# A change to a kernel

A Trainium2 kernel in Tile for eight cores. Each change is traced through the code before it is run; then its result is given, and at the end why.

## The inputs

From the reference program:

~~~python
kernel_name = 'mk_seq_preln_d2_jaxref_r8_ab8d63'
~~~

The reference program's inputs, by name, type and shape, before any split over the cores:

~~~text
L0_attn_x: bfloat16 [1, 1024, 256]
L0_attn_Wq: bfloat16 [256, 256]
L0_attn_Wk: bfloat16 [256, 256]
L0_attn_Wv: bfloat16 [256, 256]
L0_attn_Wo: bfloat16 [256, 256]
L0_ffn_w_gate_up: bfloat16 [2048, 256]
L0_ffn_w_down: bfloat16 [256, 1024]
L1_attn_wq: bfloat16 [256, 2048]
L1_attn_wk: bfloat16 [256, 512]
L1_attn_wv: bfloat16 [256, 512]
L1_attn_wo: bfloat16 [2048, 256]
L1_ffn_w_fc: bfloat16 [1024, 256]
L1_ffn_w_proj: bfloat16 [256, 1024]
~~~

## The kernel

This version passes the check below.

~~~python
from contextlib import ExitStack
import numpy as np
import ml_dtypes
from concourse import mybir
import concourse.bass as bass
ACT = mybir.ActivationFunctionType
ALU = mybir.AluOpType
AX = mybir.AxisListType
BF = mybir.dt.bfloat16
F32 = mybir.dt.float32
G = [list(range(8))]
ALL = ("core_a", "core_b", "hbm")
def input_shard_spec():
    return {
        "L0_attn_x": (None, ALL, None),
        "L0_ffn_w_gate_up": (ALL, None),
        "L0_ffn_w_down": (None, ALL),
        "L1_attn_wq": (None, ALL),
        "L1_attn_wk": (None, ALL),
        "L1_attn_wv": (None, ALL),
        "L1_ffn_w_fc": (ALL, None),
        "L1_ffn_w_proj": (None, ALL),
    }
def _bf(a):
    return np.ascontiguousarray(np.asarray(a, np.float32).astype(ml_dtypes.bfloat16))
def _tables():
    t = np.arange(1024, dtype=np.float32)
    fr = (np.float32(10000.0) ** (-np.arange(0, 64, 2, dtype=np.float32) / np.float32(64))).astype(np.float32)
    th = np.outer(fr, t).astype(np.float32)
    cos, sin = np.cos(th), np.sin(th)
    cosT = np.concatenate([cos] * 4, 0)
    sinT = np.concatenate([-sin, sin, -sin, sin], 0)
    kT = np.concatenate([cos, cos, -sin, sin], 0)
    return cosT, sinT, kT
def kernel(tc, ins, outs):
    nc = tc.nc
    out = outs[0]
    V, S, P, T, SP = nc.vector, nc.scalar, nc.gpsimd, nc.tensor, nc.sync
    E = mybir.EngineType
    cos_np, sin_np, ktab_np = _tables()
    tabs_d = nc.inline_tensor(_bf(np.stack([cos_np, sin_np, ktab_np], 1)), name="ropetab")
    consts_np = np.zeros((128, 384), np.float32)
    consts_np[:, 0:128] = np.eye(128)
    consts_np[:, 128:256] = np.triu(np.ones((128, 128)))
    pp = np.arange(128) % 64
    consts_np[:, 256:384] = pp[:, None] == pp[None, :]
    consts_d = nc.inline_tensor(_bf(consts_np), name="constsb")
    with tc.sbuf_pool(name="w", bufs=1) as wp, tc.sbuf_pool(name="rot", bufs=3) as rp, \
         tc.psum_pool(name="psS", bufs=2) as pS, tc.psum_pool(name="psB", bufs=2) as pB, \
         tc.psum_pool(name="psO", bufs=2) as pO, \
         tc.manual_schedule(engines={E.PE, E.Activation, E.DVE, E.Pool, E.SP}), ExitStack() as stack:
        def psS():
            return pS.tile([128, 1024], F32, name="s", tag="s")
        def psB(cols=512, dt=F32):
            return pB.tile([128, cols], dt, name="b", tag="b")
        def psO(cols=512, dt=F32):
            return pO.tile([128, cols], dt, name="o", tag="o")
        def sb(shape, nm, dt=BF):
            return wp.tile(shape, dt, name=nm)
        xs = sb([128, 256], "xs")
        cst = sb([128, 384], "cst")
        wgu, wdn = sb([128, 2, 256], "wgu"), sb([128, 2, 128], "wdn")
        wfc, wpj = sb([128, 256], "wfc"), sb([128, 2, 128], "wpj")
        wq0, wk0, wv0, wo0 = (sb([128, 2, 256], n) for n in ("wq0", "wk0", "wv0", "wo0"))
        wq1, wk1, wv1 = sb([128, 2, 256], "wq1"), sb([128, 2, 64], "wk1"), sb([128, 2, 64], "wv1")
        tabs, wo1 = sb([128, 3, 1024], "tabs"), sb([128, 16, 257], "wo1")
        r2 = lambda n: ins[n].rearrange("(t p) f -> p t f", p=128)
        ident, tri, sel = cst[:, 0:128], cst[:, 128:256], cst[:, 256:384]
        xall, w0a = sb([128, 8, 256], "xall"), sb([128, 8, 772], "w0a")
        xT, w1a = sb([128, 8, 2, 128], "xT"), sb([128, 8, 512], "w1a")
        oT, oa = sb([128, 8, 256], "oT"), sb([128, 8, 256], "oa")
        oka, okb = sb([128, 8, 2], "oka"), sb([128, 2], "okb")
        oT2, oa2 = sb([128, 8, 256], "oT2"), sb([128, 8, 256], "oa2")
        SP.dma_start(out=xs[:], in_=ins["L0_attn_x"][0])
        SP.dma_start(out=cst[:], in_=consts_d[:, :])
        SP.dma_start(out=wgu[:], in_=r2("L0_ffn_w_gate_up"))
        SP.dma_start(out=wdn[:], in_=r2("L0_ffn_w_down"))
        SP.dma_start(out=wfc[:], in_=ins["L1_ffn_w_fc"][:, :])
        SP.dma_start(out=wpj[:], in_=r2("L1_ffn_w_proj"))
        SP.dma_start(out=wk0[:], in_=r2("L0_attn_Wk"))
        SP.dma_start(out=wq0[:], in_=r2("L0_attn_Wq"))
        S.preload_act_table_set("natural_log_exp_and_others")
        e5, e6 = sb([128, 1], "e5", F32), sb([128, 1], "e6", F32)
        onesf = sb([128, 128], "onesf", F32)
        clc = sb([128, 2], "clc", F32)
        CL = float((128.0 - 1e-6) / 128.0)
        junk = sb([128, 512], "junk")
        vS = sb([128, 8, 65], "vS")
        V.memset(junk[:], 0.25)
        V.memset(e5[:], 1e-5)
        V.memset(e6[:], 1e-6)
        V.memset(onesf[:], 1.0)
        V.memset(clc[:, 0:1], CL)
        V.memset(clc[:, 1:2], -CL)
        def warm(n, mk=psS):
            d = mk()
            for _ in range(n):
                T.matmul(d[:, 0:512], lhsT=junk[:, 0:128], rhs=junk[:], start=True, stop=True)
        def stats(src, nm):
            st = sb([128, 6], "st" + nm, F32)
            mv = sb([128, 2], "mv" + nm, F32)
            V.bn_stats(st[:], src)
            V.bn_aggr(mv[:], st[:])
            return mv
        def rstd(var, eps, nm):
            rs = sb([128, 1], "rs" + nm, F32)
            S.activation(rs[:], var, ACT.Ln, bias=eps[:])
            S.activation(rs[:], rs[:], ACT.Exp, scale=-0.5)
            return rs
        def norm(src, nm, eps, want=False):
            mv = stats(src, nm)
            rs = rstd(mv[:, 1:2], eps, nm)
            y = sb([128, 256], "y" + nm)
            V.tensor_scalar(y[:], src, mv[:, 0:1], rs[:], ALU.subtract, ALU.mult)
            return (y, mv) if want else y
        def transp2(src, mk):
            pt = mk(256, BF)
            for i in range(2):
                T.transpose(pt[:, i * 128:(i + 1) * 128], src[:, i * 128:(i + 1) * 128], ident)
            return pt
        two = lambda ap: ap.rearrange("p (n f) -> p n f", n=2)
        warm(7)
        xn = norm(xs[:], "1", e5)
        w0m = sb([128, 772], "w0m")
        gs = sb([128, 2], "gs", F32)
        pw = psB(768, BF)
        for o in range(2):
            for k in range(2):
                T.transpose(pw[:, k * 256 + o * 128:k * 256 + o * 128 + 128], wgu[:, o, k * 128:(k + 1) * 128], ident)
        for k in range(2):
            T.transpose(pw[:, 512 + k * 128:640 + k * 128], wdn[:, k, :], ident)
        S.copy(w0m[:, 0:768], pw[:])
        V.tensor_reduce(gs[:, 0:1], wfc[:], axis=AX.X, op=ALU.add, apply_absolute_value=True)
        V.tensor_reduce(gs[:, 1:2], wpj[:], axis=AX.XY, op=ALU.add, apply_absolute_value=True)
        V.tensor_copy(w0m[:, 768:770], gs[:])
        V.tensor_tensor(w0m[:, 770:772], gs[:], w0m[:, 768:770], ALU.subtract)
        cc = stack.enter_context(tc.collective(replica_groups=G, shared_outs=[xall[:], w0a[:], xT[:], w1a[:], oT[:], oa[:], oka[:], oT2[:], oa2[:]], sems=9))
        sx, sw0, sxT, sw1, soT, soa, sok, soT2, soa2 = cc.sems
        def send(dst, src, sem, repeat):
            return cc.remote_dma_broadcast_einops(dst, src, remote_sem=sem, repeat=repeat)
        n1 = send(xall[:], xn[:], sx, "R p f -> S p R f")
        n2 = send(w0a[:], w0m[:], sw0, "R p f -> S p R f")
        P.memset(vS[:], 1.0)
        onesb, mh = sb([128, 128], "onesb"), sb([128, 1], "mh", F32)
        P.memset(onesb[:], 1.0)
        P.memset(mh[:], -0.5)
        P.memset(okb[:], 1.0)
        cc.wait_inc(sx, n1, acquire=[xall[:]])
        V.memset(wv0[:, 0, 0:1], 0.0)
        SP.dma_start(out=wv0[:], in_=r2("L0_attn_Wv"))
        SP.dma_start(out=wo0[:], in_=r2("L0_attn_Wo"))
        pt = transp2(xn[:], psO)
        xnT = sb([128, 2, 128], "xnT")
        S.copy(xnT[:], two(pt[:]))
        pw2 = psB(512, BF)
        for k in range(2):
            T.transpose(pw2[:, k * 128:(k + 1) * 128], wfc[:, k * 128:(k + 1) * 128], ident)
            T.transpose(pw2[:, 256 + k * 128:384 + k * 128], wpj[:, k, :], ident)
        wT1 = sb([128, 512], "wT1")
        S.copy(wT1[:], pw2[:])
        warm(6)
        Gh, Gl, Th, Tl = (sb([128, 2, 256], n) for n in ("Gh", "Gl", "Th", "Tl"))
        for m in range(2):
            g_ = psB(256)
            for r in range(8):
                T.matmul(g_[:], lhsT=xall[:, r, m * 128:(m + 1) * 128], rhs=xall[:, r, :], start=r == 0, stop=r == 7)
            S.copy(Gh[:, m, :], g_[:])
            V.tensor_tensor(Gl[:, m, :], g_[:], Gh[:, m, :], ALU.subtract)
        sc0 = float(1.0 / np.sqrt(8.0))
        warm(1)
        ts = [psO(256), psO(256)]
        n = 0
        for src in (Gh, Gl):
            for k in range(2):
                for m in range(2):
                    T.matmul(ts[m][:], lhsT=src[:, k, m * 128:(m + 1) * 128], rhs=wk0[:, k, :], start=n == 0, stop=n == 3)
                n += 1
        for m in range(2):
            S.activation(Th[:, m, :], ts[m][:], ACT.Copy, scale=-sc0)
            V.scalar_tensor_tensor(Tl[:, m, :], ts[m][:], -sc0, Th[:, m, :], ALU.mult, ALU.subtract)
        warm(1)
        ss = [psB(256), psB(256)]
        n = 0
        for src in (Th, Tl):
            for k in range(2):
                for m in range(2):
                    T.matmul(ss[m][:], lhsT=wq0[:, k, m * 128:(m + 1) * 128], rhs=src[:, k, :], start=n == 0, stop=n == 3)
                n += 1
        pv = psO(256)
        for f in range(2):
            for k in range(2):
                T.matmul(pv[:, f * 128:(f + 1) * 128], lhsT=wv0[:, k, f * 128:(f + 1) * 128], rhs=xnT[:, k, :], start=k == 0, stop=k == 1)
        vT = sb([128, 2, 128], "vT")
        A, wos, B = (sb([128, 2, 256], n) for n in ("A", "wos", "B"))
        mn, sm, rsm = (sb([128, 2], n, F32) for n in ("mn", "sm", "rsm"))
        for m in range(2):
            V.tensor_reduce(mn[:, m:m + 1], ss[m][:], axis=AX.X, op=ALU.min)
        for m in range(2):
            S.activation(A[:, m, :], ss[m][:], ACT.Exp, bias=mn[:, m:m + 1], scale=-1.0, accum_out=sm[:, m:m + 1])
        S.copy(vT[:], two(pv[:]))
        for m in range(2):
            V.reciprocal(rsm[:, m:m + 1], sm[:, m:m + 1])
            V.tensor_scalar(wos[:, m, :], wo0[:, m, :], rsm[:, m:m + 1], None, ALU.mult)
        warm(4)
        bs = [psB(256), psB(256)]
        for k in range(2):
            for m in range(2):
                T.matmul(bs[m][:], lhsT=A[:, k, m * 128:(m + 1) * 128], rhs=wos[:, k, :], start=k == 0, stop=k == 1)
        S.copy(B[:, 0, :], bs[0][:])
        V.tensor_copy(B[:, 1, :], bs[1][:])
        warm(1)
        p_ = psO(256)
        for k in range(2):
            T.matmul(p_[:], lhsT=vT[:, k, :], rhs=B[:, k, :], start=k == 0, stop=k == 1)
        x1 = sb([128, 256], "x1", F32)
        V.tensor_tensor(x1[:], p_[:], xs[:], ALU.add)
        SP.dma_start(out=wq1[:], in_=r2("L1_attn_wq"))
        SP.dma_start(out=wk1[:], in_=r2("L1_attn_wk"))
        SP.dma_start(out=wv1[:], in_=r2("L1_attn_wv"))
        SP.dma_start(out=tabs[:], in_=tabs_d[:, :, :])
        SP.dma_start(out=wo1[:, :, 0:256], in_=r2("L1_attn_wo"))
        cc.wait_inc(sw0, n2, acquire=[w0a[:]])
        gsum, gam, thr, nthr = (sb([128, 2], n, F32) for n in ("gsum", "gam", "thr", "nthr"))
        x1n = norm(x1[:], "2", e5)
        S.preload_act_table_set("silu_and_others")
        warm(8)
        pt = transp2(x1n[:], psO)
        x1T = sb([128, 2, 128], "x1T")
        V.tensor_copy(x1T[:], two(pt[:]))
        V.tensor_reduce(gsum[:], w0a[:, :, 768:772].rearrange("p r (h t) -> p t r h", h=2), axis=AX.XY, op=ALU.add)
        t3_ = [psS(), psS()]
        gb = [t[:, 0:256] for t in t3_] + [psB(256)[:], psO(256)[:]]
        ub = [t[:, 512:768] for t in t3_] + [psB(256)[:], psO(256)[:]]
        def gu(dst, t, j):
            for k in range(2):
                T.matmul(dst[:, j * 128:(j + 1) * 128], lhsT=w0a[:, t // 2, k * 256 + (t % 2) * 128:k * 256 + (t % 2) * 128 + 128],
                         rhs=x1T[:, k, :], start=k == 0, stop=k == 1)
        sg, h0 = sb([128, 1024], "sg"), sb([128, 1024], "h0")
        for hf in range(4):
            for j in range(2):
                gu(gb[hf], 2 * hf + j, j)
            for j in range(2):
                gu(ub[hf], 8 + 2 * hf + j, j)
            sl = slice(hf * 256, hf * 256 + 256)
            S.activation(sg[:, sl], gb[hf], ACT.Silu)
            V.tensor_tensor(h0[:, sl], ub[hf], sg[:, sl], ALU.mult)
        S.preload_act_table_set("natural_log_exp_and_others")
        pg = psB(2)
        T.matmul(pg[:], lhsT=onesf[:], rhs=gsum[:], start=True, stop=True)
        p_ = psS()[:, 0:256]
        for i in range(8):
            T.matmul(p_, lhsT=h0[:, i * 128:(i + 1) * 128], rhs=w0a[:, i, 512:768], start=i == 0, stop=i == 7)
        V.tensor_scalar(gam[:], pg[:], 1.0 / (1024 * 256), None, ALU.mult)
        V.tensor_scalar(thr[:], gam[:], 1e-6, 0.5, ALU.add, ALU.mult)
        gi2 = sb([128, 2], "gi2", F32)
        V.tensor_tensor(gi2[:], gam[:], gam[:], ALU.mult)
        V.reciprocal(gi2[:], gi2[:])
        V.tensor_scalar(nthr[:], thr[:], -1.0, None, ALU.mult)
        x2 = sb([128, 256], "x2", F32)
        V.tensor_tensor(x2[:], p_, x1[:], ALU.add)
        x2n, mv3 = norm(x2[:], "3", e5, True)
        warm(8)
        pt = transp2(x2n[:], psO)
        x2T = sb([128, 2, 128], "x2T")
        V.tensor_copy(x2T[:], two(pt[:]))
        warm(9)
        w1m, lt = sb([128, 512], "w1m"), sb([128, 512], "lt")
        for i in range(2):
            sl = slice(i * 256, i * 256 + 256)
            V.tensor_scalar(lt[:, sl], wT1[:, sl], nthr[:, i:i + 1], None, ALU.is_lt)
            V.scalar_tensor_tensor(w1m[:, sl], wT1[:, sl], thr[:, i:i + 1], lt[:, sl], ALU.is_gt, ALU.subtract)
        wqs = sb([128, 2, 4, 2, 32], "wqs")
        wqv = wq1[:].rearrange("p k (h a j) -> p k h a j", h=4, a=2)
        wkd = sb([128, 2, 2, 64], "wkd")
        for k in range(2):
            for a in range(2):
                P.tensor_copy(wqs[:, k, :, a, :], wqv[:, k, :, 1 - a, :])
        P.tensor_copy(wkd[:, :, 0], wk1[:])
        for a in range(2):
            P.tensor_copy(wkd[:, :, 1, a * 32:a * 32 + 32], wk1[:, :, (1 - a) * 32:(1 - a) * 32 + 32])
        f1, f2 = sb([128, 16, 128], "f1", F32), sb([128, 16, 64], "f2", F32)
        P.tensor_tensor(f1[:], wo1[:, :, 0:128], wo1[:, :, 128:256], ALU.add)
        P.tensor_tensor(f2[:], f1[:, :, 0:64], f1[:, :, 64:128], ALU.add)
        n3 = send(xT[:], x2T[:], sxT, "R p k f -> S p R k f")
        n4 = send(w1a[:], w1m[:], sw1, "R p f -> S p R f")
        cc.wait_inc(sxT, n3, acquire=[xT[:]])
        x2c = sb([128, 256], "x2c", F32)
        ws = sb([128, 16], "ws", F32)
        qT = sb([128, 4, 2, 256], "qT")
        kT = sb([128, 1024], "kT")
        aT = sb([128, 8, 2, 128], "aT")
        wq_f = [wq1[:].rearrange("p k (m f) -> p k m f", m=2), wqs[:].rearrange("p k (m h) a j -> p k m (h a j)", m=2)]
        def kmm(dst, c):
            for k in range(2):
                T.matmul(dst, lhsT=wkd[:, k].rearrange("p a f -> p (a f)"), rhs=xT[:, 2 * c:2 * c + 2, k, :], start=k == 0, stop=k == 1)
        t3 = {}
        def kmul(src, c):
            t3[c] = rp.tile([128, 256], BF, name="t3", tag="t3", bufs=4)
            V.tensor_tensor(t3[c][:], src, tabs[:, 2, c * 256:(c + 1) * 256], ALU.mult)
        def kfin(c, copy):
            kd = psB(256)
            T.matmul(kd[:], lhsT=sel, rhs=t3[c][:], start=True, stop=True)
            copy(kT[:, c * 256:(c + 1) * 256], kd[:])
        tq = {}
        def qmm(dst, c, v):
            for m in range(2):
                for k in range(2):
                    T.matmul(dst[:, m * 256:(m + 1) * 256], lhsT=wq_f[v][:, k, m, :], rhs=xT[:, 2 * c:2 * c + 2, k, :], start=k == 0, stop=k == 1)
        def qmul(src, c, v):
            tq[v] = rp.tile([128, 2, 256], BF, name=f"t{v}", tag=f"t{v}")
            V.tensor_tensor(tq[v][:], two(src), tabs[:, v, c * 256:(c + 1) * 256].unsqueeze(1).to_broadcast([128, 2, 256]), ALU.mult)
        qc, qw = {}, {}
        def qproj(c):
            q_ = psB()
            qmm(q_[:], c, 0)
            qc[c], qw[c] = (rp.tile([128, 2, 256], BF, name=n, tag=n) for n in ("qc", "qw"))
            V.tensor_copy(qc[c][:], two(q_[:]))
            for g in range(2):
                for a in range(2):
                    p0, p1 = 64 * g + 32 * a, 64 * g + 32 * (1 - a)
                    SP.dma_start(out=qw[c][p0:p0 + 32], in_=qc[c][p1:p1 + 32])
        def qrope(c, add):
            t = [rp.tile([128, 2, 256], BF, name=f"t{v}", tag=f"t{v}") for v in range(2)]
            for v, src in enumerate((qc[c], qw[c])):
                V.tensor_tensor(t[v][:], src[:], tabs[:, v, c * 256:(c + 1) * 256].unsqueeze(1).to_broadcast([128, 2, 256]), ALU.mult)
            add.tensor_tensor(qT[:, c], t[0][:], t[1][:], ALU.add)
        def vmm(v_):
            for r in range(8):
                for k in range(2):
                    T.matmul(v_[:, r * 64:(r + 1) * 64], lhsT=xT[:, r, k, :], rhs=wv1[:, k, :], start=k == 0, stop=k == 1)
        sc1 = 0.125
        both = (0, 1)
        steps = []
        for c in (3, 1, 0):
            steps += [(c, kt, both) for kt in range(2 * c + 1)] + [(c, 2 * c + 1, (1,))]
        steps += [(2, 4, both), (2, 5, (1,))] + [(2, kt, both) for kt in range(3)] + [(2, 3, (0,)), (2, 3, (1,))]
        left = {j: j + 1 for j in range(8)}
        o_t = {}
        def scores(n):
            c, kt, jjs = steps[n]
            sl = slice(128 * jjs[0], 128 * jjs[-1] + 128)
            sp = psS()
            s4 = sp[:].rearrange("p (g m f) -> p g m f", g=2, m=2)
            for g in range(2):
                T.matmul(s4[:, g, :, sl], lhsT=kT[64 * g:64 * g + 64, kt * 128:(kt + 1) * 128],
                         rhs=qT[64 * g:64 * g + 64, c, :, sl], start=True, stop=True)
            pt = rp.tile([128, 2, 2, 256], BF, name="pt", tag="pt", bufs=5)
            S.activation(pt[:, :, :, sl], s4[:, :, :, sl], ACT.Exp, scale=sc1)
            return pt
        def mask(n, pt):
            c, kt, jjs = steps[n]
            if kt >= 2 * c:
                q0 = 128 * (kt - 2 * c)
                dg = pt[:, :, :, q0:q0 + 128].rearrange("p g m f -> p (g m) f")
                V.tensor_tensor(dg, dg, tri.unsqueeze(1).to_broadcast([128, 4, 128]), ALU.mult)
        pend = []
        def flush():
            while pend:
                j, an = pend.pop(0)
                tp = psB(256, BF)
                for m in range(2):
                    T.transpose(tp[:, m * 128:(m + 1) * 128], an[:, 128 * m:128 * m + 128], ident)
                V.tensor_copy(aT[:, j], two(tp[:]))
        def pvmm(n, pt):
            c, kt, jjs = steps[n]
            for jj in reversed(jjs):
                j = 2 * c + jj
                first = left[j] == j + 1
                left[j] -= 1
                if first:
                    o_t[j] = psO(260)
                o3 = o_t[j][:].rearrange("p (h f) -> p h f", h=4)
                for g in range(2):
                    for m in range(2):
                        T.matmul(o3[:, 2 * m + g, :], lhsT=pt[:, g, m, jj * 128:jj * 128 + 128], rhs=vS[:, kt, :],
                                 start=first and g == 0 and m == 0, stop=left[j] == 0, skip_group_check=True)
                if left[j] == 0:
                    rec = rp.tile([128, 4], F32, name="rec", tag="rec")
                    V.reciprocal(rec[:], o3[:, :, 64])
                    an = rp.tile([128, 256], BF, name="an", tag="an")
                    V.tensor_tensor(an[:].rearrange("p (h f) -> p h f", h=4), o3[:, :, 0:64], rec[:].unsqueeze(2).to_broadcast([128, 4, 64]), ALU.mult)
                    pend.append((j, an))
        sqk, sqq = sb([128, 1024], "sqk"), sb([128, 4, 2, 256], "sqq")
        nmx, okv, okf = sb([128, 2], "nmx"), sb([1, 4], "okv", F32), sb([1, 1], "okf", mybir.dt.int32)
        def sq_k():
            P.tensor_tensor(sqk[:], kT[:], kT[:], ALU.mult)
        def sq_q(c):
            P.tensor_tensor(sqq[:, c], qT[:, c], qT[:, c], ALU.mult)
        def norms():
            pn = psB(16)
            for i in range(8):
                for m in range(2):
                    T.matmul(pn[:, i:i + 1], lhsT=sqq[:, i // 2, m, 128 * (i % 2):128 * (i % 2) + 128], rhs=onesb[:, 0:1], start=m == 0, stop=m == 1)
            for i in range(8):
                T.matmul(pn[:, 8 + i:9 + i], lhsT=sqk[:, 128 * i:128 * i + 128], rhs=onesb[:, 0:1], start=True, stop=True)
            V.tensor_reduce(nmx[:], pn[:].rearrange("p (a b) -> p a b", a=2), axis=AX.X, op=ALU.max)
        def bound():
            pb = psB(256, BF)
            for i in range(2):
                T.transpose(pb[0:1, 128 * i:128 * i + 128], nmx[:, i:i + 1], ident)
            V.tensor_reduce(okv[:, 0:2], pb[0:1].rearrange("p (a b) -> p a b", a=2), axis=AX.X, op=ALU.max)
            V.tensor_tensor(okv[:, 2:3], okv[:, 0:1], okv[:, 1:2], ALU.mult)
            V.tensor_scalar(okb[0:1, 0:1], okv[:, 2:3], float(2 * (8 * 60.0) ** 2), None, ALU.is_le)
        def safe_attention():
            ptr = psB(128, BF)
            T.transpose(ptr[:], tri, ident)
            negm = sb([128, 128], "negm", F32)
            V.tensor_scalar(negm[:], ptr[:], 1.0, 1e30, ALU.subtract, ALU.mult)
            fmx, fex, fpt = sb([128, 2], "fmx", F32), sb([128, 1024], "fex"), sb([128, 1024], "fpt")
            frc, fan = sb([128, 4], "frc", F32), sb([128, 256], "fan")
            S.preload_act_table_set("natural_log_exp_and_others")
            for j in range(8):
                w = 128 * (j + 1)
                o = psO(260)
                o3 = o[:].rearrange("p (h f) -> p h f", h=4)
                for h in range(4):
                    m, g = h // 2, h % 2
                    sp = psS()
                    for a in range(0, w, 512):
                        b = min(w, a + 512)
                        T.matmul(sp[:, a:b], lhsT=qT[64 * g:64 * g + 64, j // 2, m, 128 * (j % 2):128 * (j % 2) + 128],
                                 rhs=kT[64 * g:64 * g + 64, a:b], start=True, stop=True)
                    V.tensor_tensor(sp[:, w - 128:w], sp[:, w - 128:w], negm[:], ALU.add)
                    V.tensor_reduce(fmx[:, 0:1], sp[:, 0:w], axis=AX.X, op=ALU.max)
                    V.tensor_scalar(fmx[:, 1:2], fmx[:, 0:1], -sc1, None, ALU.mult)
                    S.activation(fex[:, 0:w], sp[:, 0:w], ACT.Exp, bias=fmx[:, 1:2], scale=sc1)
                    pb = psB(1024, BF)
                    for kt in range(j + 1):
                        T.transpose(pb[:, 128 * kt:128 * kt + 128], fex[:, 128 * kt:128 * kt + 128], ident)
                    V.tensor_copy(fpt[:, 0:w], pb[:, 0:w])
                    for kt in range(j + 1):
                        T.matmul(o3[:, h, :], lhsT=fpt[:, 128 * kt:128 * kt + 128], rhs=vS[:, kt, :],
                                 start=h == 0 and kt == 0, stop=h == 3 and kt == j, skip_group_check=True)
                V.reciprocal(frc[:], o3[:, :, 64])
                V.tensor_tensor(fan[:].rearrange("p (h f) -> p h f", h=4), o3[:, :, 0:64], frc[:].unsqueeze(2).to_broadcast([128, 4, 64]), ALU.mult)
                tp = psB(256, BF)
                for m in range(2):
                    T.transpose(tp[:, m * 128:(m + 1) * 128], fan[:, 128 * m:128 * m + 128], ident)
                V.tensor_copy(aT[:, j], two(tp[:]))
        k0, q3p, q3s = psB(256), psB(), psO()
        kmm(k0[:], 0)
        qmm(q3p[:], 3, 0)
        qmm(q3s[:], 3, 1)
        kmul(k0[:], 0)
        qmul(q3p[:], 3, 0)
        kfin(0, S.copy)
        qmul(q3s[:], 3, 1)
        V.tensor_tensor(qT[:, 3], tq[0][:], tq[1][:], ALU.add)
        k12, v_ = psO(), psO()
        kmm(k12[:, 0:256], 1)
        kmm(k12[:, 256:512], 2)
        pts = {0: scores(0)}
        kmul(k12[:, 0:256], 1)
        kmul(k12[:, 256:512], 2)
        pts[1] = scores(1)
        kfin(1, V.tensor_copy)
        vmm(v_)
        V.tensor_copy(vS[:, :, 0:64], v_[:].rearrange("p (r f) -> p r f", r=8))
        kfin(2, V.tensor_copy)
        def k3a():
            k3 = psB(256)
            kmm(k3[:], 3)
            kmul(k3[:], 3)
        side = {0: lambda: qproj(1), 1: k3a, 2: lambda: kfin(3, V.tensor_copy), 3: lambda: (qrope(1, V), qproj(0)),
                5: lambda: qproj(2), 6: lambda: qrope(0, P), 8: lambda: (qrope(2, P), sq_k(), [sq_q(c) for c in range(4)])}
        N = len(steps)
        for n in range(N):
            if n + 2 < N:
                pts[n + 2] = scores(n + 2)
            mask(n, pts[n])
            if n:
                pt = pts.pop(n - 1)
                old, pend[:] = list(pend), []
                pvmm(n - 1, pt)
                new, pend[:] = list(pend), old
            if n in side:
                side[n]()
            if n == 0:
                V.tensor_scalar(x2c[:], x2[:], mv3[:, 0:1], None, ALU.subtract)
            else:
                flush()
                pend[:] = new
        pvmm(N - 1, pts[N - 1])
        warm(2)
        flush()
        warm(1)
        V.tensor_reduce(ws[:], f2[:], axis=AX.X, op=ALU.add)
        V.tensor_scalar(wo1[:, :, 256], ws[:], 1.0 / 256, None, ALU.mult)
        rsW = sb([128, 256], "rsW", F32)
        def tail(oT_, oa_, soT_, soa_, again):
            S.preload_act_table_set("gelu_and_others")
            if not again:
                cc.wait_inc(sw1, n4, acquire=[w1a[:]])
            n5 = cc.remote_dma_broadcast_einops(oT_[:], aT[:].rearrange("p s m f -> p s (m f)"), remote_sem=soT_, rearrange="R p S f -> S p R f")
            cc.wait_inc(soT_, n5, acquire=[oT_[:]])
            if not again:
                norms()
                pr = psB(256)
                for i in range(8):
                    T.matmul(pr[:], lhsT=onesb[:], rhs=w1a[:, i, 256:512], start=i == 0, stop=i == 7)
                V.tensor_copy(rsW[:], pr[:])
                warm(3)
            p_ = psO(257)
            for t in range(16):
                T.matmul(p_[:], lhsT=oT_[:, t // 2, (t % 2) * 128:(t % 2) * 128 + 128], rhs=wo1[:, t, :], start=t == 0, stop=t == 15)
            pm = sb([128, 1], "pm", F32)
            y4, z4 = sb([128, 256], "y4"), sb([128, 256], "z4")
            g4, cp4, sl4 = sb([128, 1], "g4", F32), sb([128, 2], "cp4", F32), sb([128, 1], "sl4", F32)
            V.tensor_copy(pm[:], p_[:, 256:257])
            V.scalar_tensor_tensor(y4[:], p_[:, 0:256], pm[:], x2c[:], ALU.subtract, ALU.add)
            V.tensor_reduce(g4[:], y4[:], axis=AX.X, op=ALU.max, apply_absolute_value=True)
            V.tensor_scalar(cp4[:], clc[:], g4[:], None, ALU.mult)
            V.tensor_scalar(z4[:], y4[:], cp4[:, 0:1], cp4[:, 1:2], ALU.min, ALU.max)
            mv4 = stats(y4[:], "4")
            x3 = sb([128, 256], "x3", F32)
            ve4 = sb([128, 1], "ve4", F32)
            V.tensor_scalar(ve4[:], mv4[:, 1:2], 1e-6, gi2[:, 0:1], ALU.add, ALU.mult)
            V.tensor_tensor(x3[:], p_[:, 0:256], x2[:], ALU.add)
            P.tensor_tensor(sl4[:], ve4[:], mh[:], ALU.pow)
            if not again:
                bound()
                n7 = send(oka[:], okb[:], sok, "R p f -> S p R f")
                cc.wait_inc(sok, n7, acquire=[oka[:]])
            warm(5)
            pt = transp2(z4[:], psB)
            z4T = sb([128, 2, 128], "z4T")
            S.copy(z4T[:], two(pt[:]))
            ph = [psO(), psB()]
            for n in range(2):
                for k in range(2):
                    T.matmul(ph[n][:], lhsT=z4T[:, k, :], rhs=w1a[:, 4 * n:4 * n + 4, k * 128:(k + 1) * 128], start=k == 0, stop=k == 1)
            hg, z5, d5, q5 = sb([128, 1024], "hg"), sb([128, 1024], "z5"), sb([128, 512], "d5"), sb([128, 1024], "q5")
            su, sq = sb([128, 2], "su", F32), sb([128, 2], "sq", F32)
            mx, sgn, g5, hl = sb([128, 4], "mx", F32), sb([128, 4], "sgn", F32), sb([128, 1], "g5", F32), sb([128, 2], "hl", F32)
            mean = sb([128, 1], "mean", F32)
            V.memset(sgn[:, 0:2], -1.0)
            V.memset(sgn[:, 2:4], 1.0)
            h512 = [slice(0, 512), slice(512, 1024)]
            for n in range(2):
                S.activation(hg[:, h512[n]], ph[n][:], ACT.Gelu, scale=sl4[:], accum_out=su[:, n:n + 1])
            for n in range(2):
                S.activation(q5[:, h512[n]], hg[:, h512[n]], ACT.Square, accum_out=sq[:, n:n + 1])
            V.tensor_scalar(d5[:], hg[:, 0:512], 1.0, -3e38, ALU.mult, ALU.max, accum_out=mx[:, 0:1])
            V.tensor_scalar(d5[:], hg[:, 0:512], -1.0, -3e38, ALU.mult, ALU.max, accum_out=mx[:, 2:3])
            V.tensor_scalar(d5[:], hg[:, 512:1024], 1.0, -3e38, ALU.mult, ALU.max, accum_out=mx[:, 1:2])
            V.tensor_scalar(mean[:], su[:, 0:1], su[:, 1:2], 1.0 / 1024, ALU.add, ALU.mult)
            V.tensor_scalar(d5[:], hg[:, 512:1024], -1.0, -3e38, ALU.mult, ALU.max, accum_out=mx[:, 3:4])
            V.scalar_tensor_tensor(mx[:], sgn[:], mean[:], mx[:], ALU.mult, ALU.add)
            V.tensor_reduce(g5[:], mx[:], axis=AX.X, op=ALU.max)
            V.tensor_scalar(hl[:], clc[:], g5[:], mean[:], ALU.mult, ALU.add)
            if not again:
                V.tensor_reduce(okf[:], oka[0:1, :, 0], axis=AX.X, op=ALU.min)
            for n in range(4):
                sl = slice(256 * n, 256 * n + 256)
                V.tensor_scalar(z5[:, sl], hg[:, sl], hl[:, 0:1], hl[:, 1:2], ALU.min, ALU.max)
            va, m2 = sb([128, 1], "va", F32), sb([128, 1], "m2", F32)
            sl5, mn5 = sb([128, 1], "sl5", F32), sb([128, 1], "mn5", F32)
            P.tensor_tensor(m2[:], mean[:], mean[:], ALU.mult)
            P.tensor_scalar(va[:], sq[:, 0:1], sq[:, 1:2], 1.0 / 1024, ALU.add, ALU.mult)
            P.tensor_tensor(va[:], va[:], m2[:], ALU.subtract)
            P.tensor_scalar(va[:], va[:], 1e-6, gi2[:, 1:2], ALU.add, ALU.mult)
            P.tensor_tensor(sl5[:], va[:], mh[:], ALU.pow)
            P.tensor_scalar(mn5[:], mean[:], sl5[:], -1.0, ALU.mult, ALU.mult)
            z5T = sb([128, 8, 128], "z5T")
            warm(9)
            x3b = sb([128, 256], "x3b", F32)
            mk = [psO, psB, psO, psB]
            ce = [S.copy, S.copy, V.tensor_copy, S.copy]
            p_ = psS()[:, 0:256]
            def proj(i0, i1):
                for i in range(i0, i1):
                    T.matmul(p_, lhsT=z5T[:, i, :], rhs=w1a[:, i, 256:512], start=i == 0, stop=i == 7)
            for n in range(4):
                pt = transp2(z5[:, 256 * n:256 * n + 256], mk[n])
                ce[n](z5T[:, 2 * n:2 * n + 2, :], two(pt[:]))
                if n == 2:
                    proj(0, 2)
            V.scalar_tensor_tensor(x3b[:], rsW[:], mn5[:], x3[:], ALU.mult, ALU.add)
            proj(2, 8)
            ob = sb([128, 256], "ob")
            V.scalar_tensor_tensor(ob[:], p_, sl5[:], x3b[:], ALU.mult, ALU.add)
            n6 = send(oa_[:], ob[:], soa_, "R p f -> S p R f")
            cc.wait_inc(soa_, n6, acquire=[oa_[:]])
            SP.dma_start(out=out[0].rearrange("(r p) f -> p r f", r=8), in_=oa_[:])
        tail(oT, oa, soT, soa, False)
        bounded = nc.values_load(okf[0:1, 0:1], engines=[E.PE, E.Activation, E.DVE, E.Pool, E.SP], min_val=0, max_val=1)
        with tc.If(bounded < 1, preferred_fallthrough_block=False):
            safe_attention()
            tail(oT2, oa2, soT2, soa2, True)
~~~

## The check

Each version is built for the chip and then run in the instruction-level simulator with its race detector on. The run must end, and the outputs must be finite and agree with the reference within bounds. A version can fail by a data race, a semaphore race, a deadlock, NaN or inf, wrong values, a read of memory that it has not written, or a refusal by the build. The simulator fills memory that was never written with NaN and refuses most reads of bytes that still belong to an earlier tile. Tile gives a tile its slot at its first write; tiles of one tag take their slots in the order in which the code first writes them, while other ready work may be reordered; a deadlock over slots is found when the kernel is built.

## Change 1, to the kernel above

~~~diff
--- before.py
+++ after.py
@@ -309,20 +309,19 @@
         def qmul(src, c, v):
             tq[v] = rp.tile([128, 2, 256], BF, name=f"t{v}", tag=f"t{v}")
             V.tensor_tensor(tq[v][:], two(src), tabs[:, v, c * 256:(c + 1) * 256].unsqueeze(1).to_broadcast([128, 2, 256]), ALU.mult)
-        qc, qw = {}, {}
-        def qproj(c):
-            q_ = psB()
-            qmm(q_[:], c, 0)
-            qc[c], qw[c] = (rp.tile([128, 2, 256], BF, name=n, tag=n) for n in ("qc", "qw"))
-            V.tensor_copy(qc[c][:], two(q_[:]))
+        qc, qw = sb([128, 3, 2, 256], "qc"), sb([128, 3, 2, 256], "qw")
+        def qproj(c, q_, copy):
+            qmm(q_, c, 0)
+            copy(qc[:, c], two(q_))
+        def qswap(c0, c1):
             for g in range(2):
                 for a in range(2):
                     p0, p1 = 64 * g + 32 * a, 64 * g + 32 * (1 - a)
-                    SP.dma_start(out=qw[c][p0:p0 + 32], in_=qc[c][p1:p1 + 32])
+                    SP.dma_start(out=qw[p0:p0 + 32, c0:c1], in_=qc[p1:p1 + 32, c0:c1])
         def qrope(c, add):
             t = [rp.tile([128, 2, 256], BF, name=f"t{v}", tag=f"t{v}") for v in range(2)]
-            for v, src in enumerate((qc[c], qw[c])):
-                V.tensor_tensor(t[v][:], src[:], tabs[:, v, c * 256:(c + 1) * 256].unsqueeze(1).to_broadcast([128, 2, 256]), ALU.mult)
+            for v, src in enumerate((qc, qw)):
+                V.tensor_tensor(t[v][:], src[:, c], tabs[:, v, c * 256:(c + 1) * 256].unsqueeze(1).to_broadcast([128, 2, 256]), ALU.mult)
             add.tensor_tensor(qT[:, c], t[0][:], t[1][:], ALU.add)
         def vmm(v_):
             for r in range(8):
@@ -443,7 +442,11 @@
         qmm(q3s[:], 3, 1)
         kmul(k0[:], 0)
         qmul(q3p[:], 3, 0)
+        q01 = psS()
+        qproj(1, q01[:, 0:512], S.copy)
         kfin(0, S.copy)
+        qproj(0, q01[:, 512:1024], S.copy)
+        qswap(0, 2)
         qmul(q3s[:], 3, 1)
         V.tensor_tensor(qT[:, 3], tq[0][:], tq[1][:], ALU.add)
         k12, v_ = psO(), psO()
@@ -461,8 +464,8 @@
             k3 = psB(256)
             kmm(k3[:], 3)
             kmul(k3[:], 3)
-        side = {0: lambda: qproj(1), 1: k3a, 2: lambda: kfin(3, V.tensor_copy), 3: lambda: (qrope(1, V), qproj(0)),
-                5: lambda: qproj(2), 6: lambda: qrope(0, P), 8: lambda: (qrope(2, P), sq_k(), [sq_q(c) for c in range(4)])}
+        side = {0: k3a, 1: lambda: kfin(3, V.tensor_copy), 2: lambda: (qproj(2, psB()[:], V.tensor_copy), qswap(2, 3), qrope(1, P)),
+                4: lambda: qrope(0, P), 7: lambda: (qrope(2, P), sq_k(), [sq_q(c) for c in range(4)])}
         N = len(steps)
         for n in range(N):
             if n + 2 < N:
~~~

### Trace

1. The diff, hunk by hunk.
 - Hunk 1: `qc`, `qw` change from `rp` tiles of tags "qc"/"qw" (3 buffers of [128,2,256]) to single `sb` tiles [128,3,2,256], indexed by c. `qproj` takes a PSUM view and a copy function. `qswap(c0, c1)` issues four SP DMAs over a range of c. `qrope` reads `src[:, c]`.
 - Hunk 2: `q01 = psS()` (tag "s", 1024 fp32, two banks) holds q of c=1 in columns 0:512 and c=0 in 512:1024. ScalarE copies both halves, around `kfin(0, S.copy)`; then `qswap(0, 2)`.
 - Hunk 3: `side` moves `k3a` to 0, `kfin(3)` to 1, `qproj(2)`+`qswap(2,3)`+`qrope(1,P)` to 2, `qrope(0,P)` to 4, and `qrope(2,P)` with the squares to 7.

2. Space. Old: two tags × 3 buffers × 2·256·2 B = 6144 B per partition. New: two tiles × 3·2·256·2 B = 6144 B. Growth is zero. PSUM pools are unchanged: "s" 2×2 banks, "b" 2, "o" 2, eight in all. No other `sb` call uses the names "qc" or "qw".

3. Who writes `qc` before it is read? `copy(qc[:, c], two(q_))` writes c=1, then c=0, both before `qswap(0, 2)`, which reads `qc[p1:p1+32, 0:2]`. For c=2, `qproj(2, psB()[:], V.tensor_copy)` stands before `qswap(2, 3)` in the same tuple. Each DMA therefore has its producers earlier in the code, and Tile derives its waits from those accesses. All three indices are written.

4. Does `qswap` fill all of `qw`? The (g,a) trips: (0,0) p0=0, p1=32; (0,1) p0=32, p1=0; (1,0) p0=64, p1=96; (1,1) p0=96, p1=64. All four 32-partition blocks are written with the other half of the same head. For c range 0:2 each side is [32,2,2,256], 2048 contiguous bytes per partition. Partitions come from dim 0 only, as the Trainium skill's DMA page demands. Nothing casts, so SP may issue it.

 `qrope(1)` reads `qw[:, 1]` after that DMA, `qrope(0)` reads `qw[:, 0]`, and `qrope(2)` reads `qw[:, 2]` after `qswap(2, 3)`. Neither tile is written twice, so the rotation's old write-after-read case is gone. The DMA for c=2 touches bytes disjoint from `qw[:, 1]`, which `qrope(1, P)` reads at about the same time.

5. Is `q01` legal in PSUM? `qmm` writes `dst[:, m*256:(m+1)*256]`: columns 0:256 and 256:512 for c=1, 512:768 and 768:1024 for c=0. One fp32 bank is 512 columns, so no matmul crosses a bank. In each half the m=0 group stops (k=1) before m=1 starts. The PSUM page says `start` clears bits over the bank and leaves the data, so the finished m=0 half stands. ScalarE may read PSUM; its output is bf16 in SBUF. `Copy` is in every table set.

 Could ScalarE read bank 0 while PE writes bank 1? Yes, but those are different banks, and the copy of each half depends on that half's matmuls.

6. Does holding `q01` block the "s" tag? Earlier "s" tiles are warm tiles and the FFN `p_`, whose reader `V.tensor_tensor(x2[:], p_, ...)` precedes the exchange. After `q01` come scores(0) and scores(1). If `q01` takes slot X, scores(0) takes the other and scores(1) waits for `q01` to be released, that is, for the c=0 copy.
 - ScalarE order: copy qc1, copy kT chunk 0, copy qc0, Exp(0), Exp(1).
 - PE order: qmm(1), kfin(0) matmul, qmm(0), kmm(1), kmm(2), scores(0), scores(1).
 - The kT copy waits on `kfin`'s matmul, which needs `t3[0]` from `kmul(k0)`; VectorE reaches that without needing ScalarE.
 No step points backward, so there is no cycle.

7. The "b" tag: k0, q3p, kd0, kd1, kd2, k3, kd3, q(2), then flush transposes. kd0 needs k0 read by `kmul`; kd1 needs q3p read by `qmul`; kd2 needs kd0 read by ScalarE; k3 needs kd1's VectorE copy; kd3 needs kd2's copy; q(2) needs k3's `kmul`; the next tile needs kd3's copy. Each releaser stands earlier in its own queue than anything waiting on the new tile. The first flush with work comes after j=6 completes, well past n=2.

8. Is `kT` ready under the new schedule? `steps` has indices 0–7 for c=3, 8–11 for c=1, 12–13 for c=0, 14–20 for c=2. At trip n, scores(n+2) is emitted before `side[n]`. scores(6) needs kT chunk 3 and is emitted at n=4; `kfin(3)` runs at n=1, using `t3[3]` made by `k3a` at n=0. scores(2) to scores(5) need chunks 1 and 2, finished before the loop. Tag "t3" still gets four tiles in four buffers.

9. Is `qT` ready? scores(8), c=1, is emitted at n=6; `qrope(1)` at n=2. scores(12), c=0, at n=10; `qrope(0, P)` at n=4. scores(14), c=2, at n=12; `qrope(2, P)` at n=7. `sq_q` over all c follows `qrope(2, P)` in the same tuple on Pool, and every `qT` slice is written before it. `sq_k` at 7 follows `kfin(3)` at 1.

10. Tags "t0"/"t1" see four tiles in three buffers: c=3, 1, 0, 2. The fourth reuses the first, whose reader is the VectorE add into `qT[:, 3]`, done before the loop. Pool adds only SBUF operands. Table slices per c are unchanged, so the rotation's numbers are the same.

11. `safe_attention` and the second tail never touch `qc`, `qw` or `q01`.

12. Weighing: no fault was found. The riskiest new access is `q01` holding one of two "s" slots ahead of scores(1); the `copy(qc[:, c], two(q_))` for c=0, earlier than both Exps on ScalarE, releases it. The moved `qrope(1, P)` is covered by the early `qswap(0, 2)`. The forecast is a pass.

Verdict before the run: it passes the check (chance of passing: 93 in 100).

### Result

The version passed the check.

## Why change 1 passed

A near version read memory that it had not written, or went out of bounds:

~~~text
concourse.bass_interp.WorkerFailure: Worker process crashed during simulation: 1 (exit code 1), 2 (exit code 1), 3 (exit code 1), 4 (exit code 1), 5 (exit code 1), 6 (exit code 1), 7 (exit code 1), 8 (exit code 1)
Worker 1 raised ValueError: qc_507: access pattern [[32768, 2], [1, 16384]] at element offset 16384, with 2-byte elements, spans bytes [0, 32768) of each partition, counted from the tensor's first byte there, but the tensor's bytes there are [0, 1024). On trn2 a run past the end does not wrap into the next partition: it lands on whatever is allocated after the tensor in the same one. Keep the access inside the tensor, or allocate one tensor that covers the whole range
[cut]
~~~

From that version to this one (the hunks that bear on the fault; 2 others are left out):

~~~diff
--- before.py
+++ after.py
@@ -310,16 +310,17 @@
             tq[v] = rp.tile([128, 2, 256], BF, name=f"t{v}", tag=f"t{v}")
             V.tensor_tensor(tq[v][:], two(src), tabs[:, v, c * 256:(c + 1) * 256].unsqueeze(1).to_broadcast([128, 2, 256]), ALU.mult)
-        qc, qw = {}, {}
+        qc, qw = sb([128, 3, 2, 256], "qc"), sb([128, 3, 2, 256], "qw")
         def qproj(c, q_, copy):
             qmm(q_, c, 0)
-            qc[c], qw[c] = (rp.tile([128, 2, 256], BF, name=n, tag=n) for n in ("qc", "qw"))
-            copy(qc[c][:], two(q_))
-            for a in range(2):
-                SP.dma_start(out=qw[c][:].rearrange("(g a j) m f -> a g j (m f)", g=2, a=2)[a],
-                             in_=qc[c][:].rearrange("(g a j) m f -> a g j (m f)", g=2, a=2)[1 - a])
+            copy(qc[:, c], two(q_))
+        def qswap(c0, c1):
+            for g in range(2):
+                for a in range(2):
+                    p0, p1 = 64 * g + 32 * a, 64 * g + 32 * (1 - a)
+                    SP.dma_start(out=qw[p0:p0 + 32, c0:c1], in_=qc[p1:p1 + 32, c0:c1])
         def qrope(c, add):
             t = [rp.tile([128, 2, 256], BF, name=f"t{v}", tag=f"t{v}") for v in range(2)]
-            for v, src in enumerate((qc[c], qw[c])):
-                V.tensor_tensor(t[v][:], src[:], tabs[:, v, c * 256:(c + 1) * 256].unsqueeze(1).to_broadcast([128, 2, 256]), ALU.mult)
+            for v, src in enumerate((qc, qw)):
+                V.tensor_tensor(t[v][:], src[:, c], tabs[:, v, c * 256:(c + 1) * 256].unsqueeze(1).to_broadcast([128, 2, 256]), ALU.mult)
             add.tensor_tensor(qT[:, c], t[0][:], t[1][:], ALU.add)
         def vmm(v_):
~~~

The place most likely to break was the half-swap of `qc` into `qw`, which moves 32-partition blocks by DMA. In this version each DMA takes its partitions as a plain slice of dim 0: `SP.dma_start(out=qw[p0:p0 + 32, c0:c1], in_=qc[p1:p1 + 32, c0:c1])`. The four (g, a) trips give (p0, p1) = (0, 32), (32, 0), (64, 96), (96, 64), so all 128 partitions of `qw` are filled. The new index c sits in the free dimension, inside the tile's own row.

The near version did the swap in two DMAs through `rearrange("(g a j) m f -> a g j (m f)", g=2, a=2)`. That leaves g as the leading dim and j as a later dim that steps whole partitions. The message shows it: `[[32768, 2], [1, 16384]]` at offset 16384. With 512 elements per row, 32768 is 64 partitions and 16384 is 32 rows run together, so the second dim reads 32768 bytes' worth of span in a row of 1024 bytes. The deciding rule is in the Trainium skill's DMA page: partitions come from dim 0 alone, and later dims run on inside the partition. The message reports its consequence: a run past the end does not wrap into the next partition.

The producers also hold: both copies into `qc[:, c]` precede `qswap(0, 2)`, and `qproj(2, ...)` precedes `qswap(2, 3)`.

On a chip. No chip run of this version is shown, and a pass in the simulator leaves that open.

The trace in hindsight. Step 4 decided it: it listed the four block pairs and tied the DMA legality to dim 0. Step 3 closed the producers.

Step 7 is right: the list "k0, q3p, kd0, kd1, kd2, k3, kd3, q(2)" is the order of the tiles, and "first flush with work comes after j=6 completes, well past n=2" holds, since j=6 takes kt 0 to 6, steps 0 to 6, and `pvmm(6, ...)` runs at n=7.

Two of the statements are false, and neither changes the verdict. Step 4 says that the rotation's old write-after-read case is gone, but there was none: the old tags "qc" and "qw" each got three tiles (c=1, 0, 2) in three buffers, so no slot was reused. Step 6 lists the earlier "s" tiles as the warm tiles and the FFN `p_`, and leaves out the two gate and up tiles of `t3_ = [psS(), psS()]`; their readers too stand before the exchange.

The result settles the "s" slot doubt of step 6 and the "b" chain of step 7, and the earlier scores order of steps 8 and 9 in the simulator only.

To carry over. When a change moves SBUF blocks between partitions by DMA, check that only dim 0 of each access pattern steps partitions; a rearrange that splits the partition axis and leaves part of it in a later dim runs past the tile's row.
